# A change to a kernel

A Trainium2 kernel in raw Bass. Each change is traced through the code before it is run; then its result is given, and at the end why.

## The inputs

From the reference program:

~~~python
kernel_name = 'mk_flamingo_gated_d2_seqx_r8_1c8099'
~~~

The reference program's inputs, by name, type and shape:

~~~text
x: float32 [8, 128, 128]
ctx_1024: float32 [8, 128, 128]
mask_BxS2_bf0: bool [8, 128]
g_xattn: float32 [2]
g_ffn: float32 [2]
L0_xattn_Wq: float32 [128, 1024]
L0_xattn_Wk: float32 [128, 1024]
L0_xattn_Wv: float32 [128, 1024]
L0_xattn_Wo: float32 [1024, 128]
L0_xattn_bo: float32 [128]
L0_ffn_gate_w: float32 [12, 128]
L0_ffn_expert_bias: float32 [12]
L0_ffn_w1: float32 [8, 256, 128]
L0_ffn_w2: float32 [8, 128, 256]
L1_xattn_Wq: float32 [128, 128]
L1_xattn_bq: float32 [128]
L1_xattn_Wk: float32 [128, 128]
L1_xattn_bk: float32 [128]
L1_xattn_Wv: float32 [128, 128]
L1_xattn_bv: float32 [128]
L1_xattn_Wo: float32 [128, 128]
L1_xattn_bo: float32 [128]
L1_ffn_router_w: float32 [128, 8]
L1_ffn_router_b: float32 [8]
L1_ffn_routed_w1: float32 [8, 128, 64]
L1_ffn_routed_w3: float32 [8, 128, 64]
L1_ffn_routed_w2: float32 [8, 64, 128]
L1_ffn_shared_w1: float32 [2, 128, 64]
L1_ffn_shared_w3: float32 [2, 128, 64]
L1_ffn_shared_w2: float32 [2, 64, 128]
~~~

## The kernel

This version passes the check below. Parts that the changes do not touch are left out, as marked.

~~~python
import math
from contextlib import ExitStack
import concourse.bass as bass
from concourse import mybir
F32 = mybir.dt.float32
F32R = mybir.dt.float32r
BF16 = mybir.dt.bfloat16
U8 = mybir.dt.uint8
ALU = mybir.AluOpType
ACT = mybir.ActivationFunctionType
X = mybir.AxisListType.X
P = 128
B = 8
T = B * P
HALF = T // 2
HB = B // 2
H4 = 4
G = 4
DH0 = 64
SCALE0 = DH0 ** -0.5
DH1 = 8
SCALE1 = DH1 ** -0.5
GR = H4 * DH1
E0, E0F, F0 = 12, 8, 256
# ... lines 25 to 28 left out
MASKED = -float(2 ** 100)
EPS = 1e-5
N0 = 6
N1 = 2
def build(nc, x, ctxT, mask, g_x, g_f, w0, wo0, bo0, gw0, gb0, f0w1, f0w2,
          wqk1, bqk1, wv1, bv1, wo1, bo1, gw1, gb1, f1w13, f1w2,
          ident, causal, head_row, rev0, rev1, out):
    with ExitStack() as ctx:
        def sb(name, shape, dt=F32):
            return ctx.enter_context(nc.sbuf_tensor(name, shape, dt))
        def sem(name):
            return ctx.enter_context(nc.semaphore(name))
# ... lines 41 to 69 left out
        w_raw = sb("w_raw", [P, 768])
        w_hi = sb("w_hi", [P, 768], F32R)
        w_lo = sb("w_lo", [P, 768], F32R)
# ... lines 73 to 105 left out
        ew_lo = sb("ew_lo", [P, 2 * E0F * P], F32R)
        ew_raw = gbc[1][:].rearrange("p e t -> p (e t)")
        ew2 = sb("ew2", [P, E0F, C0, P])
        gate_dram = nc.dram_tensor("gate_dram", (4, E0, HALF), F32, kind="Internal").ap()
        bank = [ctx.enter_context(nc.psum_tensor(f"bank{i}", [P, 512], F32)) for i in range(8)]
        S_BANK, T_BANK, M_BANK, O_BANK, L_BANK = bank[0:2], bank[2:4], bank[4:6], bank[6], bank[7]
        def heads(b):
            return b[:, :].rearrange("p (h k) -> p h k", h=H4)
        def half(h):
            return slice(HALF * h, HALF * (h + 1))
        def seqs(h):
            return slice(HB * h, HB * (h + 1))
        def part_of_weights(n, part):
            if part == "v":
                return slice(512, 768), at[0]["wv_split"]
            return slice(0, 512 if n == 0 else 256), at[n]["w_split"]
        TILES1 = 2 * G * HB
        K_LO, Q_LO = slice(GR, 2 * GR), slice(2 * GR, 4 * GR)
        def by_seq(ap):
            return ap[:].rearrange("p (b k) -> p b k", b=HB)
        def bank1(r, j):
            return O_BANK if r < 2 else M_BANK[j]
        def pair1(u):
            return u if u < C1 else (u - 1) % C1
        def added(u):
            return u - u // E0F
        in_x, in_ctx, in_w, in_mask, in_misc, in_f0, in_w1, in_f1 = (
            sem(n) for n in ("in_x", "in_ctx", "in_w", "in_mask", "in_misc", "in_f0", "in_w1", "in_f1"))
        consts, ctx_hi, ctx_split, mask_done, tanh_done = (
            sem(n) for n in ("consts", "ctx_hi", "ctx_split", "mask_done", "tanh_done"))
        order = {e: [sem(f"{e}_order"), 0] for e in ("dve", "pool")}
        def link(eng, name, ins):
            c = order[name]
            c[1] += 1
            ins.then_inc(c[0], 1)
            eng.wait_ge(c[0], c[1])
        def named(prefix, names):
            return {n: sem(f"{prefix}_{n}") for n in names.split()}
        ln = [named(f"n{n}", "accT_t xz stat rstd xn xnT_p xnT_hi xnT") for n in range(4)]
        tiles = "scores nmax exp rsum probs_n probsT_p probsT o_p oT y_p acc"
        at = [named("a0", "w_in w_split wv_split wo_in proj q_ready k_ready v_ready " + tiles),
              named("a1", "w_in w_split wo_in b_in b_split k_p q_p k_free q_free k_hi q_hi k_s k_ready q_ready "
                    "v_p v_sb v_zero v_ready probsT_a " + tiles)]
        ex = [named(f"f{n}", "w_in w_hi w_lo wo_in h_p hid y_p acc logit_p diff ediff gate gateT_p gateT "
                    "gate_out " + ("up" if n else "y_g")) for n in range(2)]
        gates_back = [sem(f"gates_back{i}") for i in range(5)]
        fin_t, fin, stored = sem("fin_t"), sem("fin"), sem("stored")
        block = ctx.enter_context(nc.Block())
        @block.sync
        def _(sp):
            def spread(dst, src, n, s):
                sp.dma_start(dst, src.rearrange("(a t) -> a t", a=1).to_broadcast([P, n])).then_inc(s, 16)
            sp.dma_start(x_sb[:, seqs(0), :], x.rearrange("b t d -> t b d")[:, seqs(0), :]).then_inc(in_x, 16)
            sp.dma_start(ctx_f[:, half(0)], ctxT[:, half(0)]).then_inc(in_ctx, 16)
            sp.dma_start(w_raw[:], w0[0]).then_inc(at[0]["w_in"], 16)
            sp.dma_start(id_sb[:], ident).then_inc(in_w, 16)
            spread(mask_u8[:], mask, T, in_mask)
# ... lines 163 to 173 left out
            def row(src, i):
                return src[i] if isinstance(i, int) else src[bass.ds(i, 1)].rearrange("a p n -> (a p) n")
            def attention_weights(n, w_src, width, wo_src, wo_dst, b_src=None):
                a = at[n]
                def step(s, i, ahead):
                    if ahead is not None:
                        sp.wait_ge(a["w_split"], 2 * s + 2)
                        if n == 0:
                            sp.wait_ge(a["wv_split"], 2 * s + 2)
                        sp.dma_start(w_raw[:, 0:width], row(w_src, ahead)).then_inc(a["w_in"], 16)
                        if b_src is not None:
                            sp.wait_ge(a["b_split"], s + 1)
                            sp.dma_start(b_raw[:], row(b_src, ahead)).then_inc(a["b_in"], 16)
                    if not (isinstance(s, int) and s == 0):
                        sp.wait_ge(a["y_p"], s)
                    sp.dma_start(wo_dst, row(wo_src, i)).then_inc(a["wo_in"], 16)
                step(0, 0, 1)
                with sp.Fori(1, G - 1) as i:
# ... lines 192 to 196 left out
            def expert_weights(n, w_src, w2_src):
                f, steps, width = ex[n], w_src.shape[0], w2_src.shape[2]
                if n:
                    sp.wait_ge(ex[0]["y_g"], 2 * E0F)
                sp.dma_start(ew_raw[:, 0:2 * P * steps].rearrange("p (e n) -> p e n", e=steps),
                             w_src.rearrange("e p n -> p e n")).then_inc(f["w_in"], 16)
                if n:
                    sp.wait_ge(ex[0]["y_p"], 2 * E0F)
                sp.dma_start(ew2[:, 0:steps].rearrange("p e c n -> p e (c n)")[:, :, 0:width],
                             w2_src.rearrange("e p n -> p e n")).then_inc(f["wo_in"], 16)
            def group_weights1(r):
                a = at[1]
                if r:
                    sp.wait_ge(a["w_split"], 2 * r)
                sp.dma_start(w_raw[:, 0:256], wqk1[r % G]).then_inc(a["w_in"], 16)
                if r:
                    sp.wait_ge(a["b_split"], r)
                sp.dma_start(b_raw[:], bqk1[r % G]).then_inc(a["b_in"], 16)
            expert_weights(0, f0w1, f0w2)
            attention_weights(0, w0, 768, wo0, wo_st[:].rearrange("p c n -> p (c n)"))
            sp.dma_start(wv1_sb[:], wv1).then_inc(in_w1, 16)
            spread(bv1_sb[:], bv1, P, in_w1)
            sp.dma_start(gw_sb[1][:], gw1).then_inc(in_f1, 16)
            spread(gb_sb[1][:], gb1, E1, in_f1)
            spread(rev_sb[1][:], rev1, E1, in_f1)
            sp.wait_ge(at[0]["w_split"], 4 * G)
            sp.wait_ge(at[0]["wv_split"], 4 * G)
            for r in range(3):
                group_weights1(r)
            expert_weights(1, f1w13, f1w2)
            for s in range(2 * G):
                if s + 3 < 2 * G:
                    group_weights1(s + 3)
                if s:
                    sp.wait_ge(at[1]["y_p"], s)
                sp.dma_start(wo1_st[0:GR, :], wo1[s % G]).then_inc(at[1]["wo_in"], 16)
            for h in range(2):
                sp.wait_ge(fin, h + 1)
# ... lines 235 to 237 left out
        def _(pool):
            g = nc.gpsimd
            def constants(values):
                for dst, value in values:
                    g.memset(dst, value).then_inc(consts, 1)
            def split_experts(n, piece):
                f, w = ex[n], (E0F if n == 0 else C1) * 2 * P // 4
                sl = slice(w * piece, w * (piece + 1))
                pool.wait_ge(f["w_hi"], piece + 1)
                g.tensor_tensor(ew_lo[:, sl], ew_raw[:, sl], ew_hi[:, sl].bitcast(F32), ALU.subtract
                                ).then_inc(f["w_lo"], 1)
            def split_lo(n, s, part):
                sl, done = part_of_weights(n, part)
                pool.wait_ge(done, 2 * s + 1)
                g.tensor_tensor(w_lo[:, sl], w_raw[:, sl], w_hi[:, sl].bitcast(F32), ALU.subtract
                                ).then_inc(done, 1)
            def norm(n, h):
                s = ln[n]
                pool.wait_ge(s["stat"], h + 1)
                if n == h == 0:
                    pool.wait_ge(consts, 3)
                link(pool, "pool", g.tensor_scalar(var_eps[:, seqs(h)], mv[:, seqs(h), 1], EPS, None, ALU.add))
                g.tensor_tensor(rstd[:, seqs(h)], var_eps[:, seqs(h)], neg_half[:, seqs(h)], ALU.pow
                                ).then_inc(s["rstd"], 1)
            def best_difference(n, h):
                pool.wait_ge(ex[n]["diff"], h + 1)
                g.tensor_tensor(rs[:, 3, :], euler[:], rs[:, 2, :], ALU.pow).then_inc(ex[n]["ediff"], 1)
            def zero_experts(h):
                pool.wait_ge(ex[0]["gate"], 2 * h + 2)
                g.tensor_tensor(xz[:, seqs(h), :], xn[:, seqs(h), :],
                                wzero[:, seqs(h)].unsqueeze(2).to_broadcast([P, HB, P]), ALU.mult
                                ).then_inc(ln[2]["xz"], 1)
            def normalise(a, s, t, flat=False):
                pool.wait_ge(a["rsum"], HB * s + t + 1)
                if t >= 2 or flat and s:
                    pool.wait_ge(a["probsT_p"], HB * s + t - 1)
                g.tensor_tensor(probs_n[:, t % 2], probs[:, t % 2],
                                rsum[:, t % 2, :].unsqueeze(2).to_broadcast([P, H4, P]), ALU.mult
                                ).then_inc(a["probs_n"], 1)
            def main0(s, ahead, layer=None, diff=False):
                for t in range(HB):
                    normalise(at[0], s, t)
                    if t == 1 and ahead:
                        split_lo(0, s + 1, "kq")
                    if t == 2 and layer:
                        norm(*layer)
                    if t == 2 and diff:
                        best_difference(0, 0)
                    if t == 2 and ahead:
                        split_lo(0, s + 1, "v")
            def attention0(layers):
# ... lines 289 to 298 left out
                main0(G + 3, False)
            def keys1(r):
                a = at[1]
                pool.wait_ge(a["k_hi"], r + 1)
                g.tensor_tensor(k1f[:, r % 2], k1f[:, r % 2], by_seq(k1hi).bitcast(F32), ALU.subtract
                                ).then_inc(a["k_s"], 1)
            def queries1(r):
                a = at[1]
                pool.wait_ge(a["q_hi"], r + 1)
                if r > 1:
                    pool.wait_ge(a["scores"], HB * (r - 1))
                g.tensor_tensor(by_seq(q1s[:, r % 2]), q1f, by_seq(q1hi).bitcast(F32), ALU.subtract
                                ).then_inc(a["q_ready"], 1)
            def slots1(hooks):
                for q in range(-1, TILES1):
                    s, t = divmod(q, HB)
                    if q + 1 < TILES1:
                        normalise(at[1], (q + 1) // HB, (q + 1) % HB, flat=True)
                    if q >= 0:
                        if t == 2 and s + 2 < 2 * G:
                            keys1(s + 2)
                        if t == 2 and s + 3 < 2 * G:
                            split_lo(1, s + 3, "kq")
                        if t == 3 and s + 2 < 2 * G:
                            queries1(s + 2)
                    for hook in hooks.get((s, t), ()):
                        hook()
            def expert(n, u):
                f = ex[n]
                if n == 0 and u % E0F:
                    pool.wait_ge(f["y_g"], u + 1)
                    h, e = divmod(u, E0F)
                    if e > 1:
                        pool.wait_ge(f["acc"], added(u - 1))
                    g.tensor_tensor(accT[:, half(h)], accT[:, half(h)], y_g[:, u % 2, :], ALU.add
                                    ).then_inc(f["acc"], 1)
            def experts(n, hooks):
                for u in range(2 * (E0F if n == 0 else C1)):
                    expert(n, u)
                    if u in hooks:
                        hooks[u]()
            constants(((neg_half[:], -0.5), (euler[:], math.e), (kpad[:], 0.0)))
            norm(0, 0)
            split_lo(0, 0, "kq")
            constants(((vpad[:], 0.0), (k1hi[:].bitcast(F32), 0.0), (q1hi[:].bitcast(F32), 0.0), (oT1[:], 0.0),
                       (wo1_st[:], 0.0), (bscale[:, 0:1], SCALE1), (bscale[:, 1:2], 1.0)))
            split_lo(0, 0, "v")
            attention0(((0, 1), (1, 0)))
            pool.wait_ge(at[0]["scores"], 2 * G * HB)
            g.memset(v1pad, 0.0).then_inc(at[1]["v_zero"], 1)
            split_lo(1, 0, "kq")
            experts(0, {0: lambda: norm(1, 1), 4: lambda: best_difference(0, 1), 6: lambda: zero_experts(1),
                        E0F: lambda: norm(2, 0), E0F + 1: lambda: keys1(0), E0F + 4: lambda: split_lo(1, 1, "kq"),
                        E0F + 5: lambda: queries1(0), E0F + 6: lambda: keys1(1),
                        E0F + 7: lambda: (split_lo(1, 2, "kq"), queries1(1))})
            slots1({(0, 3): [lambda: norm(2, 1)], (0, 1): [lambda: split_experts(1, 0)],
                    (1, 1): [lambda: split_experts(1, 1)], (2, 1): [lambda: split_experts(1, 2)],
                    (3, 1): [lambda: split_experts(1, 3)], (4, 3): [lambda: norm(3, 0)],
                    (6, 2): [lambda: best_difference(1, 0)]})
            norm(3, 1)
            experts(1, {1: lambda: best_difference(1, 1)})
        @block.scalar
        def _(act):
            sc = nc.scalar
            def split_experts(n, piece):
                f, w = ex[n], (E0F if n == 0 else C1) * 2 * P // 4
                sl = slice(w * piece, w * (piece + 1))
                act.wait_ge(f["w_in"], 16)
                if n and piece == 0:
                    act.wait_ge(ex[0]["h_p"], 4 * E0F)
                sc.activation(ew_hi[:, sl], ew_raw[:, sl], ACT.Copy).then_inc(f["w_hi"], 1)
            def split_hi(n, s, part, used):
                sl, done = part_of_weights(n, part)
                if used is not None:
                    act.wait_ge(*used)
                act.wait_ge(at[n]["w_in"], 16 * s + 16)
                sc.activation(w_hi[:, sl], w_raw[:, sl], ACT.Copy).then_inc(done, 1)
            def xnT_hi_copy(n, h):
                act.wait_ge(ln[n]["xnT_p"], h + 1)
                sc.activation(xnT_hi[:, half(h)], L_BANK[:], ACT.Copy).then_inc(ln[n]["xnT_hi"], 1)
            def softmax(a, s, t, flat=False):
                act.wait_ge(a["nmax"], HB * s + t + 1)
                if t >= 2 or flat and s:
                    act.wait_ge(a["probs_n"], HB * s + t - 1)
                for h in range(H4):
                    sc.activation(probs[:, t % 2, h, :], heads(S_BANK[t % 2])[:, h, :], ACT.Exp,
                                  bias=nmax[:, t % 2, h:h + 1], accum_out=sums[:, t % 2, h:h + 1]
                                  ).then_inc(a["exp"], 1)
            def queries0(s, p):
                a = at[0]
                act.wait_ge(a["proj"], N0 * s + 2 * p + 2)
                sc.activation(qT[:, p, :], M_BANK[1][:], ACT.Copy, scale=SCALE0).then_inc(a["q_ready"], 1)
            def values0(s, j):
                a = at[0]
                act.wait_ge(a["proj"], N0 * s + 5 + j)
                dst = vpad[:, 2 * j:2 * j + 2].rearrange("p b (c h) d -> p (b c) (h d)", h=2)
                src = M_BANK[j][:].rearrange("p (m d) -> p m d", m=4)
                for hh in range(2):
                    sc.activation(dst[:, :, 192 * hh:192 * hh + DH0], src[:, :, DH0 * hh:DH0 * (hh + 1)], ACT.Copy
                                  ).then_inc(a["v_ready"], 1)
            def keys1(r):
                a = at[1]
                act.wait_ge(a["k_p"], r + 1)
                if r == 0:
                    act.wait_ge(at[0]["o_p"], 2 * G * HB)
                elif r > 1:
                    act.wait_ge(a["k_ready"], H4 * (r - 1))
                act.wait_ge(a["b_split"], r + 1)
                sc.activation(k1f[:, r % 2], bank1(r, 0)[:].rearrange("p (b k) -> p b k", b=HB), ACT.Identity,
                              bias=bqk[:, 1:2]).then_inc(a["k_free"], 1)
            def queries1(r):
                a = at[1]
                act.wait_ge(a["q_p"], r + 1)
                if r:
                    act.wait_ge(a["q_ready"], r)
                sc.activation(q1f, bank1(r, 1)[:].rearrange("p (b k) -> p b k", b=HB), ACT.Identity,
                              bias=bqk[:, 0:1], scale=SCALE1).then_inc(a["q_free"], 1)
            def probsT1(s):
                a = at[1]
                act.wait_ge(a["probsT_p"], HB * s + 3)
                act.wait_ge(a["o_p"], HB * s + 1)
                sc.activation(probsT[:, 0], heads(T_BANK[0]), ACT.Copy).then_inc(a["probsT_a"], 1)
            def slots1(hooks):
                for q in range(-1, TILES1):
                    s, t = divmod(q, HB)
                    if q + 1 < TILES1:
                        softmax(at[1], (q + 1) // HB, (q + 1) % HB, True)
                    if q >= 0 and t == 0 and s + 2 < 2 * G:
                        keys1(s + 2)
                    if q >= 0:
                        if t == 2:
                            probsT1(s)
                        if t == 1 and s + 2 < 2 * G:
                            queries1(s + 2)
                            if s + 3 < 2 * G:
                                split_hi(1, s + 3, "kq", (at[1]["q_p"], s + 3))
                    for hook in hooks.get((s, t), ()):
                        hook()
            def main0(s, ahead):
                a = at[0]
                for t in range(HB):
                    softmax(a, s, t)
                    if t < 2:
                        values0(s, t)
                    if t == 1 and ahead:
                        split_hi(0, s + 1, "kq", (a["proj"], N0 * s + 4))
                    if t == 2 and ahead:
                        split_hi(0, s + 1, "v", (a["proj"], N0 * s + 6))
            def gates_out(n, h):
                f, rows = ex[n], E0 if n == 0 else E1S
                act.wait_ge(f["gateT_p"], h + 1)
                if h or n:
                    prev, k = (ex[n], 16 * h) if h else (ex[0], 32)
                    act.wait_ge(prev["gate_out"], k)
                sc.activation(gateT[0:rows, :], L_BANK[0:rows, :], ACT.Copy).then_inc(f["gateT"], 1)
                act.wait_ge(f["gateT"], h + 1)
                act.dma_start(gate_dram[2 * n + h, 0:rows, :], gateT[0:rows, :]).then_inc(f["gate_out"], 16)
            def gates_in_(n, h):
                f = ex[n]
                act.wait_ge(f["gate_out"], 16 * (h + 1))
                if h:
                    act.wait_ge(f["w_lo"], 4)
                    act.wait_ge(*((f["y_g"], E0F - 1) if n == 0 else (f["up"], 2 * (C1 - 1))))
                if n == 0:
                    for c in range(4):
                        pair = slice(2 * c, 2 * c + 2)
                        act.dma_start(gbc[h][:, pair], gate_dram[h:h + 1, pair, :].to_broadcast([P, 2, HALF])
                                      ).then_inc(gates_back[c], 16)
                else:
                    rows = gate_dram[2 + h:3 + h, 0:E1, :].rearrange("a (c j) t -> a j c t", j=2)
                    for j in range(2):
                        act.dma_start(gbc[h][F1 * j:F1 * (j + 1), 0:C1 - 1, :],
                                      rows[:, j].to_broadcast([F1, C1 - 1, HALF])).then_inc(gates_back[4], 16)
# ... lines 472 to 494 left out
            def expert(n, u):
                f = ex[n]
                for c in range(C0 if n == 0 else 1):
                    act.wait_ge(f["h_p"], 2 * u + c + 1)
                    if u >= 2:
                        act.wait_ge(f["y_p"], u - 1)
                    sc.activation(hid[:, u % 2, c, :], bank[2 * (u % 2) + c][:], ACT.Silu).then_inc(f["hid"], 1)
            def experts(n, hooks):
                steps = E0F if n == 0 else C1
                for u in range(2 * steps):
                    expert(n, u)
                    for hook in hooks.get(u, ()):
                        hook()
            def split_ctx(h):
                act.wait_ge(in_ctx, 16 * h + 16)
                sc.activation(ctxT_hi[:, half(h)], ctx_f[:, half(h)], ACT.Copy).then_inc(ctx_hi, 1)
            split_ctx(0)
            split_hi(0, 0, "kq", None)
            xnT_hi_copy(0, 0)
            split_hi(0, 0, "v", None)
            act.wait_ge(in_misc, 80)
            sc.activation(tanh_g[:], gates_in[:], ACT.Tanh).then_inc(tanh_done, 1)
            split_ctx(1)
            act.wait_ge(consts, 10)
            attention0()
            split_hi(1, 0, "kq", (at[0]["proj"], 2 * G * N0))
            experts(0, {3: [lambda: xnT_hi_copy(1, 1)],
                        7: [lambda: gates_out(0, 1), lambda: gates_in_(0, 1)],
                        E0F: [lambda: keys1(0)],
                        E0F + 3: [lambda: xnT_hi_copy(2, 0)],
                        E0F + 4: [lambda: queries1(0), lambda: split_hi(1, 1, "kq", (at[1]["q_p"], 1))],
                        E0F + 6: [lambda: keys1(1)],
                        E0F + 7: [lambda: queries1(1), lambda: split_hi(1, 2, "kq", (at[1]["q_p"], 2))]})
            slots1({(1, 1): [lambda: xnT_hi_copy(2, 1)], (0, 1): [lambda: split_experts(1, 0)],
                    (1, 0): [lambda: split_experts(1, 1)], (2, 0): [lambda: split_experts(1, 2)],
                    (3, 0): [lambda: split_experts(1, 3)], (5, 1): [lambda: xnT_hi_copy(3, 0)],
                    (7, 0): [lambda: gates_out(1, 0)], (7, 3): [lambda: gates_in_(1, 0)]})
            experts(1, {1: [lambda: xnT_hi_copy(3, 1)], 4: [lambda: gates_out(1, 1), lambda: gates_in_(1, 1)]})
        @block.vector
        def _(dve):
            v = nc.vector
            def residual_sum(n, h):
                s = ln[n]
                if n > 0:
                    dve.wait_ge(s["accT_t"], h + 1)
# ... lines 540 to 549 left out
            def statistics(n, h):
                for b in range(HB * h, HB * (h + 1)):
                    ins = v.bn_stats(stats[:, b, :], x_sb[:, b, :])
                link(dve, "dve", ins)
                for b in range(HB * h, HB * (h + 1)):
                    ins = v.bn_aggr(mv[:, b, :], stats[:, b, :])
                ins.then_inc(ln[n]["stat"], 1)
            def residual_stats(n, h):
                if n > 0:
                    residual_sum(n, h)
                statistics(n, h)
            def normed(n, h):
                dve.wait_ge(ln[n]["rstd"], h + 1)
                dve.wait_ge(ln[n]["stat"], h + 1)
                for b in range(HB * h, HB * (h + 1)):
                    v.tensor_scalar(xn[:, b, :], x_sb[:, b, :], mv[:, b, 0:1], rstd[:, b:b + 1],
                                    ALU.subtract, ALU.mult).then_inc(ln[n]["xn"], 1)
            def xnT_lo_copy(n, h):
                s = ln[n]
                dve.wait_ge(s["xnT_hi"], h + 1)
                v.tensor_tensor(xnT_lo[:, half(h)], L_BANK[:], xnT_hi[:, half(h)].bitcast(F32), ALU.subtract
                                ).then_inc(s["xnT"], 1)
                if n % 2:
                    v.tensor_copy(xnT[:, half(h)], L_BANK[:]).then_inc(s["xnT"], 1)
            def route_best(n, h, parts=(0, 1)):
# ... lines 575 to 578 left out
                L = logit[:, :, 0:ne]
                def first_best(src, best, onehot):
                    link(dve, "dve", v.tensor_reduce(rs[:, best, :], src, X, ALU.max))
                    link(dve, "dve", v.tensor_tensor(t_(2), src, wide(rs[:, best, :]), ALU.is_equal))
                    link(dve, "dve", v.tensor_tensor(t_(2), t_(2), over(rev_sb[n]), ALU.mult))
                    link(dve, "dve", v.tensor_reduce(rs[:, 7, :], t_(2), X, ALU.max))
                    link(dve, "dve", v.tensor_tensor(t_(onehot), t_(2), wide(rs[:, 7, :]), ALU.is_equal))
# ... lines 586 to 610 left out
            def tile_max(a, s, t):
                dve.wait_ge(a["scores"], HB * s + t + 1)
                v.tensor_reduce(nmax[:, t % 2, :], heads(S_BANK[t % 2]), X, ALU.max, negate=True
                                ).then_inc(a["nmax"], 1)
            def tile_rsum(a, s, t, flat=False):
                dve.wait_ge(a["exp"], H4 * (HB * s + t + 1))
                if t >= 2 or flat and s:
                    dve.wait_ge(a["probs_n"], HB * s + t - 1)
                v.reciprocal(rsum[:, t % 2, :], sums[:, t % 2, :]).then_inc(a["rsum"], 1)
            def tile_probsT(a, s, t):
                dve.wait_ge(a["probsT_p"], HB * s + t + 1)
                if t >= 2:
                    dve.wait_ge(a["o_p"], HB * s + t - 1)
                v.tensor_copy(probsT[:, t % 2], heads(T_BANK[t % 2])).then_inc(a["probsT"], 1)
            def tile_probsT1(s, t):
                a = at[1]
                dve.wait_ge(a["probsT_p"], HB * s + t + 1)
                if t >= 2 or s:
                    dve.wait_ge(a["o_p"], HB * s + t - 1)
                v.tensor_copy(probsT[:, t % 2], heads(T_BANK[t % 2])).then_inc(a["probsT"], 1)
            def tile_oT(n, s, t):
                a = at[n]
                if n and s and t == 0:
                    dve.wait_ge(a["y_p"], s)
                dve.wait_ge(a["o_p"], HB * s + t + 1)
                if n == 0:
                    v.tensor_copy(oT[:, :, P * t:P * (t + 1)], O_BANK[:, 0:2 * P].rearrange("p (a q) -> p a q", a=2)
                                  ).then_inc(a["oT"], 1)
                else:
                    v.tensor_copy(oT1[0:GR, P * t:P * (t + 1)], O_BANK[0:GR, 0:P]).then_inc(a["oT"], 1)
            def add_output(n, s, first, h):
                a = at[n]
                dve.wait_ge(a["y_p"], s + 1)
                if first:
                    v.tensor_scalar(accT[:, half(h)], M_BANK[0][:], col[:, n:n + 1], None, ALU.add).then_inc(a["acc"], 1)
                else:
                    dve.wait_ge(a["acc"], s)
                    v.tensor_tensor(accT[:, half(h)], M_BANK[0][:], accT[:, half(h)], ALU.add).then_inc(a["acc"], 1)
            def keys0(s, p):
                a = at[0]
                dve.wait_ge(a["proj"], N0 * s + 2 * p + 1)
                src = M_BANK[0][:].rearrange("p (b k) -> p b k", b=HB)
                for hh in range(2):
                    rows = slice(DH0 * hh, DH0 * (hh + 1))
                    v.tensor_copy(kpad[rows, p, :, hh, :], src[rows]).then_inc(a["k_ready"], 1)
            def tail_and_keys0(s, tail, between=None):
                a = at[0]
                if tail:
# ... lines 659 to 670 left out
            def biases1(s):
                a = at[1]
                dve.wait_ge(a["b_in"], 16 * s + 16)
                if s:
                    dve.wait_ge(a["q_free"], s)
                v.tensor_tensor(bqk[:], b_raw[:], bscale[:], ALU.mult).then_inc(a["b_split"], 1)
            def values_all1(h):
                a = at[1]
                dve.wait_ge(a["v_p"], h + 1)
                dve.wait_ge(in_w1, 32)
                v.tensor_tensor(v1_sb, (M_BANK[1] if h else O_BANK)[:].rearrange("p (b d) -> p b d", b=HB),
                                bv1_sb[:].unsqueeze(1).to_broadcast([P, HB, P]), ALU.add).then_inc(a["v_sb"], 1)
            def values1(r):
                a = at[1]
                dve.wait_ge(a["v_sb"], r // G + 1)
                if r == 0:
                    dve.wait_ge(a["v_zero"], 1)
                if r > 1:
                    dve.wait_ge(a["o_p"], HB * (r - 1))
                for hd in range(H4):
                    c = GR * (r % G) + DH1 * hd
                    v.tensor_copy(v1pad[:, r % 2, :, hd, DH1 * hd:DH1 * (hd + 1)], v1_sb[:, :, c:c + DH1]
                                  ).then_inc(a["v_ready"], 1)
            def key_hi1(r):
                a = at[1]
                dve.wait_ge(a["k_free"], r + 1)
                if r:
                    dve.wait_ge(a["k_s"], r)
                v.tensor_copy(by_seq(k1hi)[K_LO], k1f[K_LO, r % 2]).then_inc(a["k_hi"], 1)
            def query_hi1(r):
                a = at[1]
                dve.wait_ge(a["q_free"], r + 1)
                if r:
                    dve.wait_ge(a["q_ready"], r)
                v.tensor_copy(by_seq(q1hi)[Q_LO], q1f[Q_LO]).then_inc(a["q_hi"], 1)
            def spread_keys1(r, head_pair):
                a = at[1]
                dve.wait_ge(a["k_s"], r + 1)
                if r > 1:
                    dve.wait_ge(a["scores"], HB * (r - 1))
                for hd in head_pair:
                    v.tensor_scalar(k1pad[:, r % 2, :, hd, :], k1f[:, r % 2], col[:, 2 + hd:3 + hd], None, ALU.mult
                                    ).then_inc(a["k_ready"], 1)
            def slots1(hooks):
                a = at[1]
                for q in range(-2, TILES1 + 1):
                    s, t = divmod(q, HB)
                    if q + 2 < TILES1:
                        tile_max(a, (q + 2) // HB, (q + 2) % HB)
                    if 0 <= q + 1 < TILES1:
                        tile_rsum(a, (q + 1) // HB, (q + 1) % HB, True)
                    if 0 <= q < TILES1 and t != 2:
                        tile_probsT1(s, t)
                    if q >= 0 and t == 2 and s:
                        add_output(1, s - 1, (s - 1) % G == 0, (s - 1) // G)
                    if q >= 1:
                        tile_oT(1, (q - 1) // HB, (q - 1) % HB)
                    if q >= 0:
                        ahead = s + 2 < 2 * G
                        if t == 0 and 2 <= s + 1 < 2 * G:
                            spread_keys1(s + 1, (2, 3))
                        if t == 1 and ahead:
                            key_hi1(s + 2)
                        if t == 1 and 2 <= s + 1 < 2 * G:
                            values1(s + 1)
                        if t == 2 and ahead:
                            query_hi1(s + 2)
                        if t == 3 and ahead:
                            spread_keys1(s + 2, (0, 1))
                        if t == 3 and s + 3 < 2 * G:
                            biases1(s + 3)
                        if t == 3 and s == G - 2:
                            values_all1(1)
                    for hook in hooks.get((s, t), ()):
                        hook()
                add_output(1, 2 * G - 1, False, 1)
            def main0(s, other, first, after_rsum1=None, after_rsum2=None):
                a = at[0]
                tile_max(a, s, 0)
                tile_max(a, s, 1)
                tile_rsum(a, s, 0)
                tile_max(a, s, 2)
                if other is not None:
                    add_output(0, s - 1, first, other)
                tile_rsum(a, s, 1)
                if after_rsum1:
                    after_rsum1()
                tile_probsT(a, s, 0)
                tile_max(a, s, 3)
                tile_rsum(a, s, 2)
                if after_rsum2:
                    after_rsum2()
                tile_probsT(a, s, 1)
                tile_oT(0, s, 0)
# ... lines 765 to 818 left out
            def expert1_output(u):
                f, h = ex[1], u // C1
                if u % C1 == C1 - 1:
                    dve.wait_ge(f["y_p"], u + 1)
                    v.tensor_copy(accT[:, half(h)], M_BANK[h][:]).then_inc(f["acc"], 1)
            def finish(h):
                dve.wait_ge(fin_t, h + 1)
                v.scalar_tensor_tensor(xn[:, seqs(h), :], L_BANK[:].rearrange("p (b d) -> p b d", b=HB),
                                       tanh_g[:, 3:4], x_sb[:, seqs(h), :], ALU.mult, ALU.add).then_inc(fin, 1)
            dve.wait_ge(in_x, 16)
            residual_stats(0, 0)
            def split_ctx(h):
                dve.wait_ge(ctx_hi, h + 1)
                v.tensor_tensor(ctxT_lo[:, half(h)], ctx_f[:, half(h)], ctxT_hi[:, half(h)].bitcast(F32), ALU.subtract
                                ).then_inc(ctx_split, 1)
# ... lines 834 to 838 left out
            def make_mask(h):
                dve.wait_ge(in_mask, 32)
                v.scalar_tensor_tensor(maskb[:, seqs(h), :], by_seq(mask_u8[:, half(h)]), MASKED,
                                       causal_sb[:].unsqueeze(1).to_broadcast([P, HB, P]), ALU.mult, ALU.min
                                       ).then_inc(mask_done, 1)
# ... lines 844 to 884 left out
        def _(pe):
            mm = nc.tensor.matmul
            def three(out_, w, m):
                mm(out_, w[0], m[0], start=True, stop=False)
                mm(out_, w[0], m[1], start=False, stop=False)
                return mm(out_, w[1], m[0], start=False, stop=True)
            def four_transposes(src):
                for b in range(HB):
                    ins = nc.tensor.transpose(L_BANK[:, P * b:P * (b + 1)], src(b), id_sb[:])
                return ins
            def acc_transposes(done, h):
                four_transposes(lambda b: accT[:, HALF * h + P * b:HALF * h + P * (b + 1)]).then_inc(done, 1)
            def xn_transposes(n, h):
                pe.wait_ge(ln[n]["xn"], HB * (h + 1))
                four_transposes(lambda b: xn[:, HB * h + b, :]).then_inc(ln[n]["xnT_p"], 1)
            def logits(n, h):
                ne = E0 if n == 0 else E1
                pe.wait_ge(ln[2 * n + 1]["xnT"], 2 * (h + 1))
                for b in range(HB):
                    o = HALF * h + P * b
                    ins = mm(L_BANK[:, ne * b:ne * (b + 1)], xnT[:, o:o + P], gw_sb[n][:], start=True, stop=True)
                ins.then_inc(ex[n]["logit_p"], 1)
            def gate_transposes(n, h):
                rows = E0 if n == 0 else E1S
                pe.wait_ge(ex[n]["gate"], (2 if n == 0 else 1) * (h + 1))
                for b in range(HB):
                    ins = nc.tensor.transpose(L_BANK[0:rows, P * b:P * (b + 1)], gate[:, b, 0:rows], id_sb[:])
                ins.then_inc(ex[n]["gateT_p"], 1)
            def key_or_query0(s, h, p, j):
                a = at[0]
                if p == j == 0:
                    if isinstance(s, int) and s % G == 0:
                        pe.wait_ge(ctx_split, h + 1)
                    pe.wait_ge(a["w_split"], 2 * s + 2)
                if p:
                    pe.wait_ge(a["k_ready"], 4 * s + 2) if j == 0 else pe.wait_ge(a["q_ready"], 2 * s + 1)
                elif j == 0 and not (isinstance(s, int) and s < 2):
                    pe.wait_ge(a["acc"], s - 1)
# ... lines 923 to 930 left out
            def project_values0(s, h, j):
                a = at[0]
                pe.wait_ge(a["k_ready"], 4 * s + 4) if j == 0 else pe.wait_ge(a["q_ready"], 2 * s + 2)
                if j == 0:
                    pe.wait_ge(a["wv_split"], 2 * s + 2)
                for c in range(2):
                    o = HALF * h + P * (2 * j + c)
                    ins = three(M_BANK[j][:, 256 * c:256 * (c + 1)], [m[:, o:o + P] for m in (ctxT_hi, ctxT_lo)],
                                (w_hi[:, 512:768], w_lo[:, 512:768]))
                ins.then_inc(a["proj"], 1)
            def scores0(s, h, t):
                a = at[0]
                if t == 0:
                    pe.wait_ge(a["q_ready"], 2 * s + 2)
                    pe.wait_ge(a["k_ready"], 4 * s + 4)
                if t >= 2:
                    pe.wait_ge(a["exp"], H4 * (HB * s + t - 1))
# ... lines 948 to 956 left out
            def scores1(s, t):
                a = at[1]
                if t == 0:
                    pe.wait_ge(a["q_ready"], s + 1)
                    pe.wait_ge(a["k_ready"], H4 * (s + 1))
                if t >= 2 or s:
                    pe.wait_ge(a["exp"], H4 * (HB * s + t - 1))
                mm(S_BANK[t % 2][:], q1s[:, s % 2, P * t:P * (t + 1)],
                   k1pad[:, s % 2, t].rearrange("p h k -> p (h k)"), start=True, stop=True
                   ).then_inc(a["scores"], 1)
            def transposed1(q):
                s, t = divmod(q, HB)
                if t == 2:
                    pe.wait_ge(at[1]["probsT_a"], s + 1)
                else:
                    pe.wait_ge(at[1]["probsT"], (HB - 1) * s + min(t + 1, HB - 1))
            def turn(n, s, t):
                a = at[n]
                pe.wait_ge(a["probs_n"], HB * s + t + 1)
                if n:
                    if t >= 2 or s:
                        transposed1(HB * s + t - 2)
                elif t >= 2:
                    pe.wait_ge(a["probsT"], HB * s + t - 1)
                for hd in range(H4):
                    ins = nc.tensor.transpose(heads(T_BANK[t % 2])[:, hd, :], probs_n[:, t % 2, hd, :], id_sb[:])
                ins.then_inc(a["probsT_p"], 1)
            def values(n, s, t):
                a = at[n]
                if t == 0:
                    pe.wait_ge(a["v_ready"], 4 * s + 4)
                if n:
                    transposed1(HB * s + t)
                else:
                    pe.wait_ge(a["probsT"], HB * s + t + 1)
                if not (isinstance(s, int) and s == 0 and t == 0):
                    pe.wait_ge(a["oT"], HB * s + t)
                for hd in range(H4):
                    if n == 0:
                        ins = mm(O_BANK[:, P * (hd // 2):P * (hd // 2 + 1)], vpad[:, t, hd, :], probsT[:, t % 2, hd, :],
                                 start=(hd % 2 == 0), stop=(hd % 2 == 1))
                    else:
                        ins = mm(O_BANK[0:GR, 0:P], v1pad[:, s % 2, t, hd, :], probsT[:, t % 2, hd, :],
                                 start=(hd == 0), stop=(hd == H4 - 1))
                ins.then_inc(a["o_p"], 1)
            def output(n, s, bank_read):
                a = at[n]
                pe.wait_ge(a["oT"], HB * (s + 1))
                pe.wait_ge(a["wo_in"], 16 * s + 16)
                pe.wait_ge(*bank_read)
                if n == 0:
                    for p in range(2):
                        ins = mm(M_BANK[0][:], wo_st[:, p, :], oT[:, p, :], start=(p == 0), stop=(p == 1))
                else:
                    ins = mm(M_BANK[0][:], wo1_st[:], oT1[:], start=True, stop=True)
                ins.then_inc(a["y_p"], 1)
            def junction0(s, h, tail, after_turn3=None):
                key_or_query0(s, h, 0, 0)
                if tail:
# ... lines 1016 to 1019 left out
                key_or_query0(s, h, 1, 0)
                if tail:
                    turn(0, s - 1, 3)
                if after_turn3:
                    after_turn3()
                if tail:
                    values(0, s - 1, 2)
                key_or_query0(s, h, 1, 1)
                if tail:
                    values(0, s - 1, 3)
            def keys1(r):
                a = at[1]
                pe.wait_ge(a["w_split"], 2 * r + 2)
                if r == 0:
                    pe.wait_ge(at[0]["oT"], 2 * G * HB)
                elif r == 1:
                    pe.wait_ge(a["q_free"], 1)
                elif r == 2:
                    pe.wait_ge(ex[0]["y_g"], 2 * E0F)
                elif r == 3:
                    pe.wait_ge(a["k_free"], 3)
                else:
                    pe.wait_ge(a["acc"], r - 3)
                three(bank1(r, 0)[:], (w_hi[:, P:2 * P], w_lo[:, P:2 * P]),
                      [m[:, half(r // G)] for m in (ctxT_hi, ctxT_lo)]).then_inc(a["k_p"], 1)
            def queries1(r):
                a = at[1]
                if r == 0:
                    pe.wait_ge(a["v_sb"], 1)
                elif r == 1:
                    pe.wait_ge(a["k_free"], 2)
                elif r > 2:
                    pe.wait_ge(a["q_free"], r)
                    if r == G + 1:
                        pe.wait_ge(a["v_sb"], 2)
                pe.wait_ge(ln[2]["xnT"], r // G + 1)
                three(bank1(r, 1)[:], (w_hi[:, 0:P], w_lo[:, 0:P]),
                      [m[:, half(r // G)] for m in (xnT_hi, xnT_lo)]).then_inc(a["q_p"], 1)
            def values_all1(h):
                a = at[1]
                if h == 0:
                    pe.wait_ge(in_w1, 32)
                    pe.wait_ge(a["k_free"], 1)
                else:
                    pe.wait_ge(a["q_free"], G + 1)
                for b in range(HB):
                    o = HALF * h + P * b
                    ins = mm((M_BANK[1] if h else O_BANK)[:, P * b:P * (b + 1)], ctx_f[:, o:o + P], wv1_sb[:],
                             start=True, stop=True)
                ins.then_inc(a["v_p"], 1)
            def slots1(hooks):
                for q in range(-2, TILES1 + 1):
                    s, t = divmod(q, HB)
                    if q + 2 < TILES1:
                        scores1((q + 2) // HB, (q + 2) % HB)
                    if 0 <= q < TILES1:
                        turn(1, s, t)
                    if 0 <= q < TILES1:
                        if t == 2 and s == G - 2:
                            values_all1(1)
                        if t == 1 and s:
                            output(1, s - 1, (at[1]["k_free"], s + 3) if s + 2 < 2 * G else
                                   (at[1]["acc"], s - 1))
                    if q >= 1:
                        values(1, (q - 1) // HB, (q - 1) % HB)
                    if q >= 0 and t == 0 and s + 2 < 2 * G:
                        queries1(s + 2)
                    if q >= -1 and t == 3 and s + 3 < 2 * G:
                        keys1(s + 3)
                    for hook in hooks.get((s, t), ()):
                        hook()
                output(1, 2 * G - 1, (at[1]["acc"], 2 * G - 1))
            def main0(s, h, add, after_v=None, after_scores3=None, end=None):
                a = at[0]
                scores0(s, h, 0)
                project_values0(s, h, 0)
                scores0(s, h, 1)
                project_values0(s, h, 1)
                if after_v:
                    after_v()
                scores0(s, h, 2)
                if add:
                    output(0, s - 1, (a["v_ready"], 4 * s + 2))
                turn(0, s, 0)
                scores0(s, h, 3)
                if after_scores3:
                    after_scores3()
                turn(0, s, 1)
                values(0, s, 0)
                if end:
                    end()
# ... lines 1111 to 1113 left out
                def second_half_in():
                    pe.wait_ge(ln[0]["xnT"], 1)
                    xn_transposes(0, 1)
# ... lines 1117 to 1121 left out
                def first_half_back():
                    pe.wait_ge(at[0]["acc"], G)
                    pe.wait_ge(ln[0]["xnT"], 2)
                    acc_transposes(ln[1]["accT_t"], 0)
# ... lines 1126 to 1140 left out
            def expert_hidden(n, u):
                f, side, h = ex[n], u % 2, u // (E0F if n == 0 else C1)
                e = u % E0F if n == 0 else pair1(u)
                if u == 0:
                    pe.wait_ge(f["w_hi"], 4)
                    pe.wait_ge(f["w_lo"], 4)
                if u >= 2:
                    if n == 0:
# ... lines 1149 to 1155 left out
            def expert_output(n, u):
                f, side, e = ex[n], u % 2, u % E0F if n == 0 else pair1(u)
                if u == 0:
                    pe.wait_ge(f["wo_in"], 16)
                if u >= 2 and n == 0:
                    pe.wait_ge(f["y_g"], u - 1)
# ... lines 1162 to 1173 left out
            def experts(n, hooks):
                steps = 2 * (E0F if n == 0 else C1)
                expert_hidden(n, 0)
                for u in range(steps):
                    if u in hooks:
                        hooks[u]()
                    if u + 1 < steps:
                        expert_hidden(n, u + 1)
                    expert_output(n, u)
            def sums_back(m, h, complete, bank_read):
                pe.wait_ge(*complete)
                pe.wait_ge(*bank_read)
                acc_transposes(ln[m]["accT_t"] if m < 4 else fin_t, h)
# ... lines 1187 to 1211 left out
def kernel(**inp):
# ... lines 1213 to 1224 left out
    group = lambda bias: np.tile(bias.reshape(G, GR), (1, 4)).T
    four = lambda w: np.tile(w.reshape(G, GR, P).transpose(0, 2, 1), (1, 1, 4))
# ... lines 1227 to 1247 left out
    args = {k: nc.dram_tensor(f"in_{k}", v.shape, mybir.dt.from_np(v.dtype), kind="ExternalInput").ap()
            for k, v in arrays.items()}
    out = nc.dram_tensor("out_x", (B, P, P), F32, kind="ExternalOutput").ap()
# ... lines 1251 to 1254 left out
~~~

## The check

Each version is built for the chip and then run in the instruction-level simulator with its race detector on. The run must end, and the outputs must be finite and agree with the reference within bounds. A version can fail by a data race, a semaphore race, a deadlock, NaN or inf, wrong values, a read of memory that it has not written, or a refusal by the build. The simulator fills memory that was never written with NaN and refuses most reads of bytes that still belong to an earlier tile.

## Change 1, to the kernel above

~~~diff
--- before.py
+++ after.py
@@ -115,10 +115,12 @@
             return slice(HALF * h, HALF * (h + 1))
         def seqs(h):
             return slice(HB * h, HB * (h + 1))
-        def part_of_weights(n, part):
+        def columns1(r):
+            return slice(2 * P * (r % 3), 2 * P * (r % 3 + 1))
+        def part_of_weights(n, part, s):
             if part == "v":
                 return slice(512, 768), at[0]["wv_split"]
-            return slice(0, 512 if n == 0 else 256), at[n]["w_split"]
+            return (slice(0, 512) if n == 0 else columns1(s)), at[n]["w_split"]
         TILES1 = 2 * G * HB
         K_LO, Q_LO = slice(GR, 2 * GR), slice(2 * GR, 4 * GR)
         def by_seq(ap):
@@ -207,8 +209,10 @@
             def group_weights1(r):
                 a = at[1]
                 if r:
-                    sp.wait_ge(a["w_split"], 2 * r)
-                sp.dma_start(w_raw[:, 0:256], wqk1[r % G]).then_inc(a["w_in"], 16)
+                    sp.wait_ge(a["w_in"], 16 * r)
+                if r > 2:
+                    sp.wait_ge(a["w_split"], 2 * (r - 2))
+                sp.dma_start(w_raw[:, columns1(r)], wqk1[r % G]).then_inc(a["w_in"], 16)
                 if r:
                     sp.wait_ge(a["b_split"], r)
                 sp.dma_start(b_raw[:], bqk1[r % G]).then_inc(a["b_in"], 16)
@@ -247,7 +251,7 @@
                 g.tensor_tensor(ew_lo[:, sl], ew_raw[:, sl], ew_hi[:, sl].bitcast(F32), ALU.subtract
                                 ).then_inc(f["w_lo"], 1)
             def split_lo(n, s, part):
-                sl, done = part_of_weights(n, part)
+                sl, done = part_of_weights(n, part, s)
                 pool.wait_ge(done, 2 * s + 1)
                 g.tensor_tensor(w_lo[:, sl], w_raw[:, sl], w_hi[:, sl].bitcast(F32), ALU.subtract
                                 ).then_inc(done, 1)
@@ -348,9 +352,10 @@
             g.memset(v1pad, 0.0).then_inc(at[1]["v_zero"], 1)
             split_lo(1, 0, "kq")
             experts(0, {0: lambda: norm(1, 1), 4: lambda: best_difference(0, 1), 6: lambda: zero_experts(1),
-                        E0F: lambda: norm(2, 0), E0F + 1: lambda: keys1(0), E0F + 4: lambda: split_lo(1, 1, "kq"),
+                        E0F: lambda: norm(2, 0), E0F + 1: lambda: keys1(0), E0F + 2: lambda: split_lo(1, 1, "kq"),
+                        E0F + 3: lambda: split_lo(1, 2, "kq"),
                         E0F + 5: lambda: queries1(0), E0F + 6: lambda: keys1(1),
-                        E0F + 7: lambda: (split_lo(1, 2, "kq"), queries1(1))})
+                        E0F + 7: lambda: queries1(1)})
             slots1({(0, 3): [lambda: norm(2, 1)], (0, 1): [lambda: split_experts(1, 0)],
                     (1, 1): [lambda: split_experts(1, 1)], (2, 1): [lambda: split_experts(1, 2)],
                     (3, 1): [lambda: split_experts(1, 3)], (4, 3): [lambda: norm(3, 0)],
@@ -368,7 +373,7 @@
                     act.wait_ge(ex[0]["h_p"], 4 * E0F)
                 sc.activation(ew_hi[:, sl], ew_raw[:, sl], ACT.Copy).then_inc(f["w_hi"], 1)
             def split_hi(n, s, part, used):
-                sl, done = part_of_weights(n, part)
+                sl, done = part_of_weights(n, part, s)
                 if used is not None:
                     act.wait_ge(*used)
                 act.wait_ge(at[n]["w_in"], 16 * s + 16)
@@ -431,7 +436,7 @@
                         if t == 1 and s + 2 < 2 * G:
                             queries1(s + 2)
                             if s + 3 < 2 * G:
-                                split_hi(1, s + 3, "kq", (at[1]["q_p"], s + 3))
+                                split_hi(1, s + 3, "kq", (at[1]["q_p"], s + 1))
                     for hook in hooks.get((s, t), ()):
                         hook()
             def main0(s, ahead):
@@ -522,9 +527,10 @@
                         7: [lambda: gates_out(0, 1), lambda: gates_in_(0, 1)],
                         E0F: [lambda: keys1(0)],
                         E0F + 3: [lambda: xnT_hi_copy(2, 0)],
-                        E0F + 4: [lambda: queries1(0), lambda: split_hi(1, 1, "kq", (at[1]["q_p"], 1))],
+                        E0F + 1: [lambda: split_hi(1, 1, "kq", None), lambda: split_hi(1, 2, "kq", None)],
+                        E0F + 4: [lambda: queries1(0)],
                         E0F + 6: [lambda: keys1(1)],
-                        E0F + 7: [lambda: queries1(1), lambda: split_hi(1, 2, "kq", (at[1]["q_p"], 2))]})
+                        E0F + 7: [lambda: queries1(1)]})
             slots1({(1, 1): [lambda: xnT_hi_copy(2, 1)], (0, 1): [lambda: split_experts(1, 0)],
                     (1, 0): [lambda: split_experts(1, 1)], (2, 0): [lambda: split_experts(1, 2)],
                     (3, 0): [lambda: split_experts(1, 3)], (5, 1): [lambda: xnT_hi_copy(3, 0)],
@@ -1040,7 +1046,8 @@
                     pe.wait_ge(a["k_free"], 3)
                 else:
                     pe.wait_ge(a["acc"], r - 3)
-                three(bank1(r, 0)[:], (w_hi[:, P:2 * P], w_lo[:, P:2 * P]),
+                c = columns1(r).start + P
+                three(bank1(r, 0)[:], (w_hi[:, c:c + P], w_lo[:, c:c + P]),
                       [m[:, half(r // G)] for m in (ctxT_hi, ctxT_lo)]).then_inc(a["k_p"], 1)
             def queries1(r):
                 a = at[1]
@@ -1053,7 +1060,8 @@
                     if r == G + 1:
                         pe.wait_ge(a["v_sb"], 2)
                 pe.wait_ge(ln[2]["xnT"], r // G + 1)
-                three(bank1(r, 1)[:], (w_hi[:, 0:P], w_lo[:, 0:P]),
+                c = columns1(r).start
+                three(bank1(r, 1)[:], (w_hi[:, c:c + P], w_lo[:, c:c + P]),
                       [m[:, half(r // G)] for m in (xnT_hi, xnT_lo)]).then_inc(a["q_p"], 1)
             def values_all1(h):
                 a = at[1]
~~~

### Trace

1. The diff, hunk by hunk.
- `columns1(r)` gives columns 256*(r%3) to 256*(r%3)+256; `part_of_weights` takes `s` and uses it for layer 1.
- `group_weights1`: the destination becomes `w_raw[:, columns1(r)]`. The wait `w_split >= 2*r` gives way to `w_in >= 16*r`, plus `w_split >= 2*(r-2)` for r > 2.
- Pool `split_lo` passes `s`. Its layer-1 calls for groups 1 and 2 move from hooks E0F+4 and E0F+7 to E0F+2 and E0F+3.
- ACT `split_hi` passes `s`. In `slots1` its gate becomes `q_p >= s + 1`. Groups 1 and 2 move to hook E0F+1 with `None` as gate.
- PE `keys1` and `queries1` read `w_hi`/`w_lo` at the offset of `columns1(r)`.

2. Shapes and bounds. r=0,3,6 give 0:256, r=1,4,7 give 256:512, and r=2,5 give 512:768. All stay within 768. K columns start at c+128 and Q columns at c, as the old 128:256 and 0:128 did within one slot. The operands keep shape and dtype, so engine legality is unchanged. The slices of `split_hi`, `split_lo`, the DMA and both matmuls agree for each r. The width question closes.

3. Can the DMAs overwrite raw weights that are still needed? r=0..2 follow SP waits `at[0]["w_split"] >= 16` and `wv_split >= 16`, so all layer-0 splits have read `w_raw`. r=3 writes 0:256 after `w_split >= 2`, r=4 writes 256:512 after `>= 4`, and r=5 writes 512:768 after `>= 6`. Whether those counts name the intended splits depends on the order of increments, taken up in steps 6 to 8. The `w_in >= 16*r` wait keeps one weight DMA in flight on its semaphore, so the count of 16 per DMA stays exact.

4. Does the early ACT hook deadlock? At u=9 ACT waits `w_in >= 32`, then `w_in >= 48`. The r=1 DMA needs only `w_in >= 16`. The r=2 DMA comes after r=1's `b_split >= 1`, made by `biases1(0)`. ACT has already waited for that same count in `keys1(0)` at u=8. `b_split >= 2` stands after the r=2 weight DMA in SP order, so `biases1(1)`, which needs `q_free >= 1`, does not hold it back. Pool's waits at u=10 and 11 need increments from ACT at u=9. No cycle appears.

5. Do the ungated writes of `w_hi` damage layer-0 operands? `split_hi(1, 0, ...)` earlier on ACT waits `proj >= 2 * G * N0` = 48, so every layer-0 projection has read both arrays. Groups 1 and 2 go to columns 256:768, which group 0 does not use. On `w_hi` itself, removing the gate is harmless. The count on `w_split` is another matter.

6. Who increments `at[1]["w_split"]`? ACT does once per hi split and Pool once per lo split. Before the change, hi(s+1) waited for `q_p >= s+1`. PE `queries1(s)` follows `keys1(s)`, which waits `w_split >= 2s+2`; so values ran hi0=1, lo0=2, hi1=3, lo1=4. Now hi1 has no gate of this kind. Could hi1 stand in for lo0 at the wait `>= 2` of `keys1(0)`? Pool issues lo0 before `experts(0)`, whose hook 0 runs `norm(1, 1)` and raises `ln[1]["rstd"]` to 2. DVE `normed(1, 1)` waits for that, PE `xn_transposes(1, 1)` waits for `xn`, and ACT `xnT_hi_copy(1, 1)` at hook 3 waits for `xnT_p >= 2`. ACT reaches hi1 at hook 9, after that copy. Each Pool core takes its share of instructions in order, so norm's completion covers lo0. The value is 2 before hi1 begins; this one closes.

7. Could hi2 stand in for lo1? At ACT hook 9, `split_hi(1, 1, "kq", None)` raises 2 to 3, and `split_hi(1, 2, "kq", None)` raises the count again, with only `w_in >= 48` before it. Pool's lo1 at hook 10 waits `>= 3`, which hi1 gives, and then adds one. hi2 and lo1 are therefore unordered, and either can take the count from 3 to 4. PE `keys1(1)` waits:
`pe.wait_ge(a["w_split"], 2 * r + 2)`, that is 4, then `pe.wait_ge(a["q_free"], 1)`.
The `q_free` increment comes from ACT `queries1(0)` at hook 12, after hi2 in the same FIFO. When PE passes both waits, hi0, lo0, hi1 and hi2 already make 4 without lo1. The wait that was to protect `w_lo[:, 384:512]` can be met without its write.

8. Does another chain order lo1 before `keys1(1)`? Through `q_free`, ACT hook 12 needs `h_p` of unit 12, `y_p >= 11` and `q_p >= 1`. PE `queries1(0)` needs `v_sb >= 1` and `ln[2]["xnT"] >= 1`. The latter rests on Pool `norm(2, 0)` at hook 8, which is before lo1 in Pool order and says nothing of lo1. Pool `keys1(0)` at hook 9 is also before it. Pool `queries1(0)` at hook 13 is after lo1, but its `q_ready` is waited for by ACT `queries1(1)`, not by PE `keys1(1)`. In the expert flow, the first Pool increment of `acc` after lo1 is the add of unit 11. The `y_g` buffer has two slots, so that add can hold back the DVE write of unit 13 at the earliest. PE `expert_output(0, u)` waits `y_g >= u - 1`, so unit 13's write is first needed by output 15. ACT `keys1(1)` stands at hook 14, so PE's projection is needed before ACT can go on to unit 15. The hook placement on PE and the body of `expert0` are left out; no printed line supplies the missing edge.

9. The same question for the later waits. `keys1(2)` waits `>= 6` and also `y_g >= 16`, which lies after further Pool adds through `y_g` reuse, so lo2 at hook 11 is probably covered. lo2's own wait `>= 5` can be met only by hi0, lo0, hi1, lo1, hi2, unless hi3 comes early. hi3 is in `slots1` (0,1), after all ACT expert work. hi4 at q=5 follows `softmax` of tile 6, which waits `probs_n >= 5`; Pool normalises tile 4 at q=3, after lo3 at q=2, so hi4 cannot stand in for lo3. SP's r=3 and r=4 DMAs come after `expert_weights(1)`, with `y_p >= 16`. The fault remains confined to group 1.

10. Are slot reuses of `w_hi` safe? hi3 writes 0:256 after `q_p >= 1`, hi4 writes 256:512 after `q_p >= 2`. `q_p >= s+1` covers the last reader of that slot, since each group's `queries1` follows its `keys1` on PE. That closes.

11. Weighing. Addressing, bounds, progress and slot reuse hold. The fault is the shared counter: hi2 and lo1 both increment `w_split` unordered, and `keys1(1)` waits for 4 which either can complete. The numeric result may well be right, as lo1 is issued early, but the wait that can be met without lo1 exists on every schedule. The unordered read of `w_lo` is its consequence and ranks second. The forecast is a semaphore race on `w_split`.

Verdict before the run: it fails with a semaphore race (chance of passing: 12 in 100).

### Result

The version failed with a data race.

~~~text
RaceCondition: Single-core race (core 0)
READ(w_lo) without proper synchronization with prior op WRITE(w_lo) which is Pool instruction #94, but this READ is only synchronized with Pool instructions through #91.
Prior Instruction I-404 :  PL TensorTensor wait:S[a1_w_split]>=3 out=[dt.float32r@w_lo_set+256:[[768, 128], [1, 256]]] in=[dt.float32@w_raw_set+256:[[768, 128], [1, 256]], dt.float32@w_hi_set+256:[[768, 128], [1, 256]]] op=AluOpType.subtract  update:S[a1_w_split]++1
Current Instruction I-3673 :  PE Matmult out=[dt.float32@bank6_set:[[512, 128], [1, 512]]] in=[dt.float32r@ctxT_hi_set:[[1024, 128], [1, 512]], dt.float32r@w_lo_set+384:[[768, 128], [1, 128]]] start_tensor_calc=False stop_tensor_calc=True tile_size=(128, 128) tile_position=(0, 0)  update:S[a1_k_p]++1
~~~

## Trying a fix

Step 7 found this: `I-404` is group 1's low split, Pool #94, and `I-3673` is `keys1(1)` reading `w_lo+384` while ordered only through Pool #91. The group-2 high split must wait for `w_split` 4, from a later hook; waiting at `E0F + 1` would deadlock.

~~~diff
--- before.py
+++ after.py
@@ -528,6 +528,6 @@
                         E0F: [lambda: keys1(0)],
                         E0F + 3: [lambda: xnT_hi_copy(2, 0)],
-                        E0F + 1: [lambda: split_hi(1, 1, "kq", None), lambda: split_hi(1, 2, "kq", None)],
-                        E0F + 4: [lambda: queries1(0)],
+                        E0F + 1: [lambda: split_hi(1, 1, "kq", None)],
+                        E0F + 4: [lambda: queries1(0), lambda: split_hi(1, 2, "kq", (at[1]["w_split"], 4))],
                         E0F + 6: [lambda: keys1(1)],
                         E0F + 7: [lambda: queries1(1)]})
~~~

Group 2's high split now increments only after both splits of groups 0 and 1, so `keys1(1)` at 4 includes Pool's write. Pool hook 10 needs only unit 10's output, available before ACT hook 12 ends. Pool hook 11 then waits for ACT hook 12, whose queries need nothing from later Pool hooks. The left-out DVE and PE hooks leave some risk of a deadlock or of a race that the first one hid, but a pass is likely. Chance of passing: 86 in 100.

The patched version passed the check.

The pass confirms that the gate at 4 and the later hook leave neither a race nor a deadlock in the simulator, left-out hooks included; the patched version was not run on a chip. The try said that Pool hook 10 "needs only unit 10's output"; it also needs `w_split` at 3, which takes ACT's hook 9, and Pool must first pass `keys1(0)`, which waits for `k_hi` from DVE. The place of that DVE call is left out, so the pass alone shows that this wait is met. It cures the fault. It gives up the ungated group-2 high split at `E0F + 1`, and Pool's group-2 low split waits for it. The wait in `keys1(1)` is another place: raised to 5, it would need group 1's low split too.

## Why change 1 failed

A wait's count protects a write only if it cannot be reached without that write's increment or one ordered after the write; otherwise another chain has to order the access. The rule comes from the code's own counts on `a["w_split"]`, which ACT and Pool share. Before the change, the gate `(at[1]["q_p"], 2)` kept group 2's high split behind `keys1(1)`. The Trainium skill's overview says that engines synchronize only through semaphores, so a chip could read stale layer-0 bytes too.

The trace in hindsight. Steps 7 and 8 reached the pair and the missing edge. Step 11 went wrong in its ranking: it called the read of `w_lo` a consequence that "ranks second" and forecast a semaphore race. It assumed that the checker objects to a wait which increments of two engines can meet, and nothing printed showed that it reports such a wait ahead of the access. Step 8 had already found that "no printed line supplies the missing edge", which leaves an unordered pair on one buffer, whatever the timing.

The patched version keeps the shared counter and passes, because hi2 can no longer supply the fourth increment.

To carry over. When a gate is removed from one of two engines that increment one semaphore, recount each wait with that engine run as far ahead as its remaining waits allow. If the count can be met without the write it guards and no other chain orders the read, the access itself is unordered.
